# A change to a kernel

A Trainium2 kernel in Tile. Each change is traced through the code before it is run; then its result is given, and at the end why.

## The inputs

The reference program's inputs, by name, type and shape:

~~~text
x: float32 [4, 256, 256]
ctx_1024: float32 [4, 4096, 256]
L0_xattn_Wq1: float32 [256, 512]
L0_xattn_Wk1: float32 [256, 512]
L0_xattn_Wv1: float32 [256, 512]
L0_xattn_Wk2: float32 [256, 512]
L0_xattn_Wv2: float32 [256, 512]
L0_xattn_Wo: float32 [512, 256]
L0_xattn_bo: float32 [256]
L0_attn_ln_w: float32 [256]
L0_attn_ln_b: float32 [256]
L0_attn_r_w1: float32 [256, 128]
L0_attn_r_b1: float32 [128]
L0_attn_r_w2: float32 [128, 1]
L0_attn_r_b2: float32 [1]
L0_attn_Wq: float32 [256, 256]
L0_attn_bq: float32 [256]
L0_attn_Wk: float32 [256, 256]
L0_attn_bk: float32 [256]
L0_attn_Wv: float32 [256, 256]
L0_attn_bv: float32 [256]
L0_attn_Wo: float32 [256, 256]
L0_attn_bo: float32 [256]
L0_attn_in_w: float32 [256, 1024]
L0_attn_conv_w: float32 [512, 4]
L0_attn_conv_b: float32 [512]
L0_attn_xproj_w: float32 [512, 48]
L0_attn_dt_w: float32 [16, 512]
L0_attn_dt_b: float32 [512]
L0_attn_A_log: float32 [512, 16]
L0_attn_Dp: float32 [512]
L0_attn_out_w: float32 [512, 256]
L0_ffn_router_w: float32 [8, 256]
L0_ffn_w_gate: float32 [8, 512, 256]
L0_ffn_w_up: float32 [8, 512, 256]
L0_ffn_w_down: float32 [8, 256, 512]
~~~

## The kernel

This version passes the check below. Parts that the changes do not touch are left out, as marked.

~~~python
from contextlib import ExitStack
import concourse.bass as bass
import concourse.tile as tile
from concourse import mybir
from concourse.masks import make_identity
from concourse._compat import with_exitstack
F32 = mybir.dt.float32
AF = mybir.ActivationFunctionType
ALU = mybir.AluOpType
AX = mybir.AxisListType
PSUM = bass.MemoryType.PSUM
P = 128
B, T, D = 4, 256, 256
S = 4096
NT = B * T // P
KD = D // P
H, HD = 8, 64
INNER = H * HD
NKEY = S + T
AH, AHD = 16, 16
KTOP = T // 4
NBOT = T - KTOP
DIN, DS, DC, DTR = 512, 16, 4, 16
NDT = DIN // P
NSS = B * NBOT
E, HID = 8, 512
NHC = HID // P
EPS = 1e-5
def bc(ap, axis, n):
    ap = ap.unsqueeze(axis)
    shape = list(ap.shape)
    shape[axis] = n
    return ap.to_broadcast(shape)
@with_exitstack
def perceiver_layer(ctx: ExitStack, tc: tile.TileContext, a: dict, out: bass.AP):
    nc = tc.nc
    const = ctx.enter_context(tc.tile_pool(name="const", bufs=1))
    resid = ctx.enter_context(tc.tile_pool(name="resid", bufs=1))
    small = ctx.enter_context(tc.tile_pool(name="small", bufs=2))
    x_sb = resid.tile([P, NT, D], F32, name="x_sb")
    nc.sync.dma_start(out=x_sb, in_=a["x"].rearrange("b (h p) d -> p (b h) d", p=P))
    ident = const.tile([P, P], F32, name="ident")
    make_identity(nc, ident)
    ones = const.tile([P, P], F32, name="ones")
    nc.gpsimd.memset(ones, 1.0)
    eps_t = const.tile([P, 1], F32, name="eps_t")
    nc.gpsimd.memset(eps_t, EPS)
    def row_bc(name):
        t = const.tile([P, D], F32, name=f"{name}_bc")
        nc.scalar.dma_start(out=t, in_=a[name].partition_broadcast(P))
        return t
    def col(pool, name, n):
        t = pool.tile([P, n], F32, name=f"{name}_col")
        nc.scalar.dma_start(out=t, in_=a[name].rearrange("(c p) -> p c", p=P))
        return t
    def rows(pool, name, n, m, q=None):
        t = pool.tile([P, n, m], F32, name=f"{name}_sb")
        (q or nc.scalar).dma_start(out=t, in_=a[name].rearrange("(c p) m -> p c m", p=P))
        return t
    ln_w = row_bc("ln_w")
    ln_b = row_bc("ln_b")
    bv_bc = row_bc("bv")
    abo_bc = row_bc("abo")
    r_w1 = rows(const, "r_w1", KD, P)
    r_w2 = rows(const, "r_w2", 1, 1)
    r_b1 = col(const, "r_b1", 1)
    r_b2 = const.tile([P, 1], F32, name="r_b2_bc")
    nc.scalar.dma_start(out=r_b2, in_=a["r_b2"].partition_broadcast(P))
    def layernorm(dst, src):
        mv = small.tile([P, NT, 2], F32, name="mv")
        for t in range(NT):
            st = small.tile([P, 6], F32, name="st")
            nc.vector.bn_stats(out=st, in_=src[:, t, :])
            nc.vector.bn_aggr(out=mv[:, t, :], in_=st)
        rs = small.tile([P, NT], F32, name="rs")
        nc.scalar.activation(rs, mv[:, :, 1], AF.Sqrt, bias=eps_t)
        nc.vector.reciprocal(rs, rs)
        for t in range(NT):
            nc.vector.tensor_scalar(
                out=dst[:, t, :], in0=src[:, t, :], scalar1=mv[:, t, 0:1],
                scalar2=rs[:, t : t + 1], op0=ALU.subtract, op1=ALU.mult,
            )
    def transpose_tokens(psp, tag, dst, src):
        for c in range(KD):
            for t0 in range(0, NT, 4):
                pt = psp.tile([P, 512], F32, tag=tag, name="ptok")
                for j in range(4):
                    nc.tensor.transpose(
                        pt[:, j * P : (j + 1) * P], src[:, t0 + j, c * P : (c + 1) * P], ident
                    )
                nc.scalar.copy(dst[:, c, t0 * P : (t0 + 4) * P], pt)
    QK = NKEY // 4
    SQ = S // 4
    CK = 512
    NCH = S // CK
    OFF = 149
    PIECES = ((0, 363), (363, 875), (875, QK))
    NHP = H // 2
    NG = B * NHP
    NJ = QK // 32
    with ExitStack() as s1:
        xs = s1.enter_context(tc.tile_pool(name="xs", bufs=1))
        ctp = s1.enter_context(tc.tile_pool(name="xctx", bufs=4))
        wk = s1.enter_context(tc.tile_pool(name="xwk", bufs=2))
        ps_s = s1.enter_context(tc.tile_pool(name="ps_s", bufs=1, space=PSUM))
        ps_o = s1.enter_context(tc.tile_pool(name="ps_o", bufs=1, space=PSUM))
        ps_m = s1.enter_context(tc.tile_pool(name="ps_m", bufs=1, space=PSUM))
        def load_weights(G):
            hp = G % NHP
            t = wk.tile([P, 5, KD, P], F32, tag="wh", name="wh")
            for i, name in enumerate(("wq1", "wk2", "wv2", "wk1", "wv1")):
                nc.sync.dma_start(
                    out=t[:, i],
                    in_=a[name].rearrange("(c p) m -> p c m", p=P)[:, :, hp * P : (hp + 1) * P],
                )
            return t
        def load_ctx(b, g):
            t = ctp.tile([P, KD, CK], F32, tag="ctx", name="ctx")
            nc.sync.dma_start(
                out=t,
                in_=a["ctxT"][b].rearrange("(c p) k -> p c k", p=P)[:, :, g * CK : (g + 1) * CK],
            )
            return t
        weights = {0: load_weights(0)}
        wo = xs.tile([P, NHC, D], F32, name="xwo_sb")
        bo_bc = row_bc("xbo")
        x1T = xs.tile([P, KD, NT * P], F32, name="x1T")
        x1 = wk.tile([P, NT, D], F32, tag="pt0", name="x1")
        layernorm(x1, x_sb)
        transpose_tokens(ps_m, "m", x1T, x1)
        nc.gpsimd.tensor_tensor(x_sb, x_sb, bc(bo_bc, 1, NT), ALU.add)
        dm = xs.tile([P, 32], F32, name="dm")
        nc.vector.tensor_reduce(
            out=dm, in_=ident.rearrange("p (c i) -> p i c", c=4), axis=AX.X, op=ALU.add
        )
        kts, qTs, vts, sus, sps, nbs, pts, pos, aos, lss = ({} for _ in range(10))
        m2s, nms = {}, {}
        def keys_out(G, k0, ps):
            n = ps.shape[1] // 4
            nc.scalar.copy(
                kts[G][:, :, k0 : k0 + n].rearrange("p q (k i) -> p q k i", i=32),
                ps.rearrange("p (k q i) -> p q k i", q=4, i=32),
            )
        def k_chunk(G, g):
            b = G // NHP
            if g == 0:
                kts[G] = wk.tile([P, 4, QK], F32, tag="kt", name="kt")
            ct = load_ctx(b, g)
            ps = ps_m.tile([P, 512], F32, tag="m", name="psk")
            for c in range(KD):
                nc.tensor.matmul(
                    ps, weights[G][:, 1, c, :], ct[:, c, :],
                    start=(c == 0), stop=(c == KD - 1),
                )
            keys_out(G, g * (CK // 4), ps)
        def k_self(G):
            tok = slice(G // NHP * T, (G // NHP + 1) * T)
            ps = ps_m.tile([P, 512], F32, tag="m", name="psks")
            for i, w in ((0, 3), (1, 0)):
                for c in range(KD):
                    nc.tensor.matmul(
                        ps[:, i * T : (i + 1) * T], weights[G][:, w, c, :], x1T[:, c, tok],
                        start=(c == 0), stop=(c == KD - 1),
                    )
            keys_out(G, SQ, ps[:, :T])
            qTs[G] = wk.tile([P, T], F32, tag="qT", name="qT")
            nc.scalar.activation(qTs[G], ps[:, T:], AF.Copy, scale=HD ** -0.5)
        def v_chunk(G, g):
            b = G // NHP
            n = 4 if g < NCH else 2
            v = wk.tile([P, 4, P], F32, tag="v", name="v", bufs=NCH + 1)
            ps = ps_m.tile([P, 512], F32, tag="m", name="psv")
            if g < NCH:
                ct = load_ctx(b, g)
            for i in range(n):
                for c in range(KD):
                    if g < NCH:
                        lhsT, w = ct[:, c, i * P : (i + 1) * P], 2
                    else:
                        lhsT, w = x1T[:, c, b * T + i * P : b * T + (i + 1) * P], 4
                    nc.tensor.matmul(
                        ps[:, i * P : (i + 1) * P], lhsT, weights[G][:, w, c, :],
                        start=(c == 0), stop=(c == KD - 1),
                    )
            nc.scalar.copy(
                v[:, :n, :].rearrange("p k d -> p (k d)"), ps[:, : n * P]
            )
            vts[G, g] = v
        def scores(n):
            G, s = divmod(n, 8)
            sus[n] = [
                ps_s.tile([P, 3 * 512], F32, tag=f"s{j}", name=f"su{j}") for j in range(2)
            ]
            for lo, hi in PIECES:
                for q in range(4):
                    for j in range(2):
                        r = slice(j * HD, (j + 1) * HD)
                        nc.tensor.matmul(
                            sus[n][j][q * 32 : (q + 1) * 32, OFF + lo : OFF + hi],
                            qTs[G][r, s * 32 : (s + 1) * 32], kts[G][r, q, lo:hi],
                            start=True, stop=True,
                        )
        def copy_max(n):
            nms[n] = wk.tile([P, 2], F32, tag="nm", name="nm")
            sps[n] = [
                wk.tile([P, QK], F32, tag=f"sp{j}", name=f"sp{j}") for j in range(2)
            ]
            for j in range(2):
                nc.vector.tensor_scalar(
                    out=sps[n][j], in0=sus[n][j][:, OFF : OFF + QK], scalar1=1.0, scalar2=None,
                    op0=ALU.mult, op1=ALU.max, accum_out=nms[n][:, j : j + 1],
                )
        def stat_turn(n):
            st = sus[n][1][:2, OFF + QK : OFF + QK + P]
            nc.tensor.transpose(st, nms[n], ident)
            m2s[n] = wk.tile([2, 32], F32, tag="m2", name="m2")
            nc.vector.tensor_reduce(
                out=m2s[n], in_=st.rearrange("p (q i) -> p i q", q=4), axis=AX.X, op=ALU.max,
                negate=True,
            )
        def stat_back(n):
            st = sus[n][1][:, OFF + QK + P : OFF + QK + P + 2]
            for q in range(4):
                nc.tensor.matmul(
                    st[q * 32 : (q + 1) * 32, :], m2s[n], ident[:2, :2], start=True, stop=True,
                )
            nbs[n] = wk.tile([P, 2], F32, tag="nb", name="nb")
            nc.vector.tensor_copy(nbs[n], st)
        def exps(n):
            G, s = divmod(n, 8)
            b, hp = divmod(G, NHP)
            if n % 32 == 0:
                lss[b] = wk.tile([P, NHP, 8, 2], F32, tag="ls", name="ls")
            for j in range(2):
                nc.scalar.activation(
                    sps[n][j], sps[n][j], AF.Exp, bias=nbs[n][:, j : j + 1],
                    accum_out=lss[b][:, hp, s, j : j + 1],
                )
        def turn(n, j):
            m, i = divmod(n, 4)
            if i == 0:
                pts[m, j] = wk.tile([P, 4, QK], F32, tag=f"pt{j}", name=f"pt{j}")
            nc.vector.transpose(pts[m, j][:, i, :], sps[n][j])
        def values(m, j0, j1):
            if j0 == 0:
                pos[m] = ps_o.tile([P, P], F32, tag="o", name="po")
            for k in range(j0, j1):
                for j in range(2):
                    nc.tensor.matmul(
                        pos[m][j * HD : (j + 1) * HD, :],
                        vts[m // 2, k // 4][:, k % 4, j * HD : (j + 1) * HD],
                        pts[m, j][:, :, k * 32 : (k + 1) * 32],
                        start=(k == 0), stop=(k == NJ - 1),
                    )
            if j1 == NJ:
                G, half = divmod(m, 2)
                b, hp = divmod(G, NHP)
                if m % 8 == 0:
                    aos[b] = wk.tile([P, NHP, T], F32, tag="ao", name="ao", bufs=1)
                nc.vector.tensor_copy(aos[b][:, hp, half * P : (half + 1) * P], pos[m])
                if m % 8 == 7:
                    later.extend(finish_batch(b))
        def finish_batch(b):
            def sums():
                ps = ps_m.tile([P, 512], F32, tag="m", name="psl")
                nc.tensor.matmul(
                    ps[:32, :64], dm, lss[b].rearrange("p h s j -> p (h s j)"),
                    start=True, stop=True,
                )
                rl = wk.tile([32, NHP, 8, 2], F32, tag="rl", name="rl", bufs=1)
                nc.vector.reciprocal(rl.rearrange("p h s j -> p (h s j)"), ps[:32, :64])
                lss[b] = rl
            def scale(hp):
                dg = wk.tile([32, 2, 8, 32], F32, tag="dg", name="dg", bufs=1)
                for j in range(2):
                    nc.gpsimd.tensor_tensor(
                        dg[:, j], bc(lss[b][:, hp, :, j], 2, 32), bc(dm[:32, :], 1, 8), ALU.mult
                    )
                ps = ps_m.tile([P, 512], F32, tag="m", name="psr")
                for j in range(2):
                    nc.tensor.matmul(
                        ps[j * HD : (j + 1) * HD, :T], ones[:32, :HD],
                        dg[:, j].rearrange("p s i -> p (s i)"), start=True, stop=True,
                    )
                nc.vector.tensor_tensor(aos[b][:, hp, :], aos[b][:, hp, :], ps[:, :T], ALU.mult)
            def project(half):
                ps = ps_m.tile([P, 512], F32, tag="m", name="psx")
                for hp in range(NHP):
                    nc.tensor.matmul(
                        ps[:, :D], aos[b][:, hp, half * P : (half + 1) * P], wo[:, hp, :],
                        start=(hp == 0), stop=(hp == NHP - 1),
                    )
                t = 2 * b + half
                nc.vector.tensor_tensor(x_sb[:, t, :], x_sb[:, t, :], ps[:, :D], ALU.add)
            yield sums
            for hp in range(NHP):
                yield lambda hp=hp: scale(hp)
            for half in range(2):
                yield lambda half=half: project(half)
        later = []
        with tc.manual_schedule():
            for g in range(NCH):
                k_chunk(0, g)
            k_self(0)
            nc.sync.dma_start(out=wo, in_=a["xwo"].rearrange("(c p) m -> p c m", p=P))
            N = 8 * NG
            for n in range(N + 5):
                G, s = divmod(n, 8)
                if n < N:
                    scores(n)
                if 1 <= n <= N:
                    exps(n - 1)
                if n < N:
                    copy_max(n)
                chunks = []
                if s == 0 and G + 1 < NG:
                    weights[G + 1] = load_weights(G + 1)
                    chunks = [lambda: k_chunk(G + 1, 0), lambda: k_chunk(G + 1, 1)]
                elif 1 <= s <= 4 and G < NG:
                    chunks = [lambda: v_chunk(G, 2 * s - 2), lambda: v_chunk(G, 2 * s - 1)]
                    if s == 4:
                        chunks.append(lambda: v_chunk(G, NCH))
                elif s >= 5 and G + 1 < NG:
                    chunks = [
                        lambda: k_chunk(G + 1, 2 * s - 8), lambda: k_chunk(G + 1, 2 * s - 7)
                    ]
                    if s == 7:
                        chunks.append(lambda: k_self(G + 1))
                m, p = divmod(n - 5, 4)
                if n >= 5:
                    values(m, 8 * p, 8 * p + 4)
                if chunks:
                    chunks[0]()
                if n >= 5:
                    values(m, 8 * p + 4, 8 * p + 8 if p < 3 else NJ)
                if n < N:
                    stat_turn(n)
                if 1 <= n <= N:
                    turn(n - 1, 0)
                for f in chunks[1:]:
                    f()
                if n < N:
                    stat_back(n)
                if 1 <= n <= N:
                    turn(n - 1, 1)
                for _ in range(min(2, len(later))):
                    later.pop(0)()
            for f in later:
                f()
    w2p = ctx.enter_context(tc.tile_pool(name="w2p", bufs=1))
    awq = rows(w2p, "awq", KD, D)
    awk = rows(w2p, "awk", KD, D)
    awv = rows(w2p, "awv", KD, D)
    awo = rows(w2p, "awo", KD, D)
    bq = col(w2p, "bq", KD)
    bk = col(w2p, "bk", KD)
    in_w = rows(w2p, "in_w", KD, 2 * DIN)
    out_w = rows(w2p, "out_w", NDT, D)
    conv_w = rows(w2p, "conv_w", NDT, DC)
    conv_b = col(w2p, "conv_b", NDT)
    xproj = rows(w2p, "xproj_w", NDT, DTR + 2 * DS)
    dt_w = w2p.tile([DTR, DIN], F32, name="dt_w_sb")
    nc.scalar.dma_start(out=dt_w, in_=a["dt_w"])
    dt_b = col(w2p, "dt_b", NDT)
    amat = rows(w2p, "A_log", NDT, DS)
    dp = col(w2p, "Dp", NDT)
    nc.scalar.activation(amat, amat, AF.Exp)
    nc.vector.tensor_scalar_mul(amat, amat, -1.0)
    with ExitStack() as s2:
        keep = s2.enter_context(tc.tile_pool(name="keep", bufs=1))
        ps_a = s2.enter_context(tc.tile_pool(name="ps_a", bufs=2, space=PSUM))
        ps_b = s2.enter_context(tc.tile_pool(name="ps_b", bufs=2, space=PSUM))
        ps_y = s2.enter_context(tc.tile_pool(name="ps_y", bufs=2, space=PSUM))
        uT = keep.tile([P, KD, NSS], F32, name="uT")
        aT = keep.tile([P, KD, B * KTOP], F32, name="aT")
        permT = keep.tile([P, NT, T], F32, name="permT")
        dsort = keep.tile([P, NT, D], F32, name="dsort")
        with tc.tile_pool(name="gate", bufs=1) as gp:
            xn = gp.tile([P, NT, D], F32, name="xn")
            layernorm(xn, x_sb)
            nc.gpsimd.tensor_tensor(x_sb, x_sb, xn, ALU.add)
            xn2 = gp.tile([P, NT, D], F32, name="xn2")
            layernorm(xn2, xn)
            nc.vector.tensor_tensor(xn2, xn2, bc(ln_w, 1, NT), ALU.mult)
            nc.vector.tensor_tensor(xn2, xn2, bc(ln_b, 1, NT), ALU.add)
            xnT = gp.tile([P, KD, NT * P], F32, name="xnT")
            transpose_tokens(ps_b, "b", xnT, xn2)
            hT = gp.tile([P, NT * P], F32, name="hT")
            ps = ps_a.tile([P, 2, 512], F32, tag="a", name="psh")
            for n in range(2):
                for c in range(KD):
                    nc.tensor.matmul(
                        ps[:, n, :], r_w1[:, c, :], xnT[:, c, n * 512 : (n + 1) * 512],
                        start=(c == 0), stop=(c == KD - 1),
                    )
            nc.scalar.activation(
                hT.rearrange("p (n m) -> p n m", n=2), ps, AF.Gelu_apprx_tanh, bias=r_b1
            )
            w2b = gp.tile([P, P], F32, name="w2b")
            nc.vector.tensor_copy(w2b, r_w2[:, 0, :].to_broadcast([P, P]))
            srow = gp.tile([P, B, T], F32, name="srow")
            ps = ps_a.tile([P, 2, 512], F32, tag="a", name="pssc")
# ... lines 403 to 406 left out
            nc.vector.tensor_scalar_add(
                srow.rearrange("p b t -> p (b t)"), ps.rearrange("p n m -> p (n m)"), r_b2
            )
            diag = gp.tile([P, NT, P], F32, name="diag")
            nc.vector.tensor_tensor(
                diag, srow.rearrange("p b (h j) -> p (b h) j", h=2), bc(ident, 1, NT), ALU.mult
            )
            scol = gp.tile([P, B, 2], F32, name="scol")
            nc.vector.tensor_reduce(
                out=scol.rearrange("p b h -> p (b h)"), in_=diag, axis=AX.X, op=ALU.add
            )
            rank = gp.tile([P, B, 2], F32, name="rank")
            for h in range(2):
                lower = gp.tile([P, T], F32, tag="lower", name="lower", bufs=2)
                nc.gpsimd.memset(lower, 1.0)
                nc.gpsimd.affine_select(
                    out=lower, in_=lower, compare_op=ALU.is_gt, fill=0.0,
                    base=h * P, pattern=[[-1, T]], channel_multiplier=1,
                )
                sc = bc(scol[:, :, h], 2, T)
                gt = gp.tile([P, B, T], F32, tag="gt", name="gt", bufs=2)
                eq = gp.tile([P, B, T], F32, tag="eq", name="eq", bufs=2)
                nc.vector.tensor_tensor(gt, srow, sc, ALU.is_gt)
                nc.vector.tensor_tensor(eq, srow, sc, ALU.is_equal)
                nc.vector.tensor_tensor(eq, eq, bc(lower, 1, B), ALU.mult)
                nc.vector.tensor_tensor(gt, gt, eq, ALU.add)
                nc.vector.tensor_reduce(out=rank[:, :, h], in_=gt, axis=AX.X, op=ALU.add)
            top = gp.tile([P, B, 2], F32, name="top")
            nc.vector.tensor_scalar(
                out=top, in0=rank, scalar1=float(KTOP), scalar2=None, op0=ALU.is_lt
            )
            tri = gp.tile([P, P], F32, name="tri")
            nc.gpsimd.affine_select(
                out=tri, in_=ones, compare_op=ALU.is_gt, fill=0.0, base=0,
                pattern=[[1, P]], channel_multiplier=-1,
            )
            ps = ps_b.tile([P, 512], F32, tag="b", name="psn")
# ... lines 444 to 447 left out
            cnt = gp.tile([P, B, 2], F32, name="cnt")
            nc.vector.tensor_copy(cnt.rearrange("p b h -> p (b h)"), ps[:, 0:NT])
            nc.vector.tensor_tensor(cnt[:, :, 1], cnt[:, :, 1], ps[:, NT : NT + B], ALU.add)
            tokid = gp.tile([P, B, 2], F32, name="tokid")
            nc.gpsimd.iota(
                tokid, pattern=[[0, B], [P, 2]], base=0, channel_multiplier=1,
                allow_small_or_imprecise_dtypes=True,
            )
            low = gp.tile([P, B, 2], F32, name="low")
            nc.vector.tensor_tensor(low, tokid, cnt, ALU.subtract)
            pos = gp.tile([P, B, 2], F32, name="pos")
            nc.vector.tensor_scalar_add(pos, cnt, float(NBOT))
            nc.vector.tensor_tensor(pos, pos, low, ALU.subtract)
            nc.vector.tensor_tensor(pos, pos, top, ALU.mult)
            nc.vector.tensor_tensor(pos, pos, low, ALU.add)
            posid = gp.tile([P, T], F32, name="posid")
            nc.gpsimd.iota(
                posid, pattern=[[1, T]], base=0, channel_multiplier=0,
                allow_small_or_imprecise_dtypes=True,
            )
            perm = gp.tile([P, NT, T], F32, name="perm")
            nc.vector.tensor_tensor(
                perm, bc(posid, 1, NT), bc(pos.rearrange("p b h -> p (b h)"), 2, T), ALU.is_equal
            )
            for b in range(B):
                ps = ps_b.tile([P, 512], F32, tag="b", name="psg")
# ... lines 474 to 481 left out
                nc.vector.tensor_copy(uT[:, :, b * NBOT : (b + 1) * NBOT], v[:, :, :NBOT])
                nc.scalar.copy(aT[:, :, b * KTOP : (b + 1) * KTOP], v[:, :, NBOT:])
                pt = ps_b.tile([P, 512], F32, tag="b", name="pspt")
                for q in range(2):
                    for h in range(2):
                        nc.tensor.transpose(
                            pt[:, q * T + h * P : q * T + (h + 1) * P],
                            perm[:, 2 * b + h, q * P : (q + 1) * P], ident,
                        )
                nc.scalar.copy(
                    permT[:, 2 * b : 2 * b + 2, :].rearrange("p q t -> p (q t)"), pt
                )
        with tc.tile_pool(name="att", bufs=1) as ap_, tc.tile_pool(name="att2", bufs=2) as ap2:
            hm1 = ap_.tile([P, 8], F32, name="hm1")
            hmask = ap_.tile([P, 8], F32, name="hmask")
            nc.gpsimd.affine_select(
                out=hm1, in_=ones[:, :8], compare_op=ALU.is_ge, fill=0.0, base=0,
                pattern=[[-AHD, 8]], channel_multiplier=1,
            )
            nc.gpsimd.affine_select(
                out=hmask, in_=hm1, compare_op=ALU.is_gt, fill=0.0, base=AHD,
                pattern=[[AHD, 8]], channel_multiplier=-1,
            )
            qa = ap_.tile([P, KD, T], F32, name="qa")
            ka = ap_.tile([P, KD, T], F32, name="ka")
            for dst, wt, bias, s in ((qa, awq, bq, AHD ** -0.5), (ka, awk, bk, 1.0)):
                ps = ps_b.tile([P, 512], F32, tag="b", name="psqk")
# ... lines 509 to 514 left out
                for m in range(KD):
                    nc.vector.tensor_scalar(
                        out=dst[:, m, :], in0=ps[:, m * T : (m + 1) * T],
                        scalar1=bias[:, m : m + 1], scalar2=s, op0=ALU.add, op1=ALU.mult,
                    )
            vbd = []
            for b in range(B):
                v = ap_.tile([P, AH // 2, 2, AHD], F32, name=f"vbd{b}")
                nc.gpsimd.memset(v, 0.0)
                ps = ps_b.tile([P, 512], F32, tag="b", name="psva")
                for j in range(2):
                    r = slice(j * KTOP, (j + 1) * KTOP)
                    for c in range(KD):
                        nc.tensor.matmul(
# ... lines 529 to 531 left out
                for j in range(2):
                    r = slice(j * KTOP, (j + 1) * KTOP)
                    nc.vector.tensor_tensor(
                        v[r, :, j, :],
                        ps[r, :D].rearrange("p (a j d) -> p a j d", j=2, d=AHD)[:, :, j, :],
                        bv_bc[r, :].rearrange("p (a j d) -> p a j d", j=2, d=AHD)[:, :, j, :],
                        ALU.add,
                    )
                vbd.append(v)
            for bp in range(B // 2):
                ps = ps_a.tile([P, 2, 512], F32, tag="a", name="psas")
                for j in range(2):
                    b = 2 * bp + j
                    for m in range(KD):
                        kbd = ap2.tile([P, 8, KTOP], F32, tag="kbd", name="kbd")
                        nc.vector.tensor_tensor(
                            kbd, bc(ka[:, m, b * KTOP : (b + 1) * KTOP], 1, 8),
                            bc(hmask, 2, KTOP), ALU.mult,
                        )
                        nc.tensor.matmul(
# ... lines 552 to 556 left out
                mx = ap2.tile([P, AH], F32, name="amx")
                nc.vector.tensor_reduce(out=mx, in_=sv, axis=AX.X, op=ALU.max)
                pa = ap2.tile([P, AH, KTOP], F32, name="pa")
                nc.vector.tensor_tensor(pa, sv, bc(mx, 2, KTOP), ALU.subtract)
                nc.scalar.activation(pa, pa, AF.Exp)
                sm = ap2.tile([P, AH], F32, name="asm")
                nc.vector.tensor_reduce(out=sm, in_=pa, axis=AX.X, op=ALU.add)
                nc.vector.reciprocal(sm, sm)
                pt = ps_a.tile([P, 2, 512], F32, tag="a", name="psat")
                paf = pa.rearrange("p h k -> p (h k)")
                for i in range(AH // 2):
                    nc.tensor.transpose(
                        pt[:, i // 4, (i % 4) * P : (i % 4 + 1) * P],
                        paf[:, i * P : (i + 1) * P], ident,
                    )
                paT = ap2.tile([P, AH // 2, P], F32, name="paT")
# ... lines 573 to 575 left out
                po = ps_b.tile([P, 512], F32, tag="b", name="psao")
# ... lines 577 to 584 left out
                oa = ap2.tile([P, AH, AHD], F32, name="oa")
# ... lines 586 to 589 left out
                pt = ps_b.tile([P, 512], F32, tag="b", name="psoT")
# ... lines 591 to 594 left out
                oaT = ap2.tile([P, KD, P], F32, name="oaT")
                nc.scalar.copy(oaT.rearrange("p c q -> p (c q)"), pt[:, : KD * P])
                for j in range(2):
                    b = 2 * bp + j
                    pd = ps_b.tile([P, 512], F32, tag="b", name="psad")
# ... lines 600 to 608 left out
        with ExitStack() as s3:
            sp = s3.enter_context(tc.tile_pool(name="ssm", bufs=1))
            xc = sp.tile([P, NDT, NSS], F32, name="xc")
            zs = sp.tile([P, NDT, NSS], F32, name="zs")
            delta = sp.tile([P, NDT, NSS], F32, name="delta")
            projT = sp.tile([DTR + 2 * DS, NSS], F32, name="projT")
            sel = sp.tile([DTR + 2 * DS, 2 * DS, P], F32, name="sel")
# ... lines 616 to 620 left out
            HS = NSS // 2
            def halves(t):
                return t.rearrange("p (n m) -> p n m", n=2)
            with tc.tile_pool(name="pre", bufs=2) as pre:
                def in_proj(m):
                    ps = ps_a.tile([P, 2, 512], F32, tag="a", name="psin")
                    for n in range(2):
                        for c in range(KD):
                            nc.tensor.matmul(
                                ps[:, n, :HS], in_w[:, c, m * P : (m + 1) * P],
                                uT[:, c, n * HS : (n + 1) * HS],
                                start=(c == 0), stop=(c == KD - 1),
                            )
                    return ps
                for m in range(NDT):
                    ps = in_proj(m)
                    xi = pre.tile([P, B, DC - 1 + NBOT], F32, name="xi")
# ... lines 638 to 642 left out
                    acc = pre.tile([P, B, NBOT], F32, name="acc")
# ... lines 644 to 658 left out
                ps = ps_a.tile([P, 2, 512], F32, tag="a", name="pspr")
# ... lines 660 to 667 left out
                ev = pre.tile([P, NDT, NSS], F32, name="ev", bufs=1)
                for m in range(NDT):
                    ps = ps_a.tile([P, 2, 512], F32, tag="a", name="psdt")
# ... lines 671 to 685 left out
            bcp = s3.enter_context(tc.tile_pool(name="bcp", bufs=1))
            grp = s3.enter_context(tc.tile_pool(name="grp", bufs=2))
            SG = 4
            for bh in range(2):
                cols = slice(bh * HS, (bh + 1) * HS)
                bcs = []
                for o, name in ((0, "bb"), (DS, "cb")):
                    t = bcp.tile([P, DS, HS], F32, name=name)
                    for s in range(0, DS, 2):
                        ps = ps_a.tile([P, 2, 512], F32, tag="a", name="psbc")
# ... lines 696 to 703 left out
                for m in range(NDT):
                    du = grp.tile([P, HS], F32, name="du")
                    nc.vector.tensor_tensor(du, delta[:, m, cols], xc[:, m, cols], ALU.mult)
                    py = ps_y.tile([P, 512], F32, tag="y", name="py")
                    for s0 in range(0, DS, SG):
                        da = grp.tile([P, SG, HS], F32, name="da")
# ... lines 710 to 717 left out
                        db = grp.tile([P, SG, HS], F32, name="db")
# ... lines 719 to 721 left out
                        hs = grp.tile([P, SG, HS], F32, name="hs")
# ... lines 723 to 734 left out
                    yv = grp.tile([P, HS], F32, name="yv", bufs=1)
# ... lines 736 to 740 left out
                for b in (2 * bh, 2 * bh + 1):
                    for q, n in ((0, P), (1, NBOT - P)):
                        pd = ps_b.tile([P, 512], F32, tag="b", name="pssd")
# ... lines 744 to 750 left out
                    for h in range(2):
                        pd = ps_b.tile([P, 512], F32, tag="b", name="psback")
# ... lines 753 to 760 left out
    with ExitStack() as s4:
        fp = s4.enter_context(tc.tile_pool(name="ffn", bufs=1))
        fw = s4.enter_context(tc.tile_pool(name="ffw", bufs=3))
        fk = s4.enter_context(tc.tile_pool(name="ffk", bufs=3))
        ps_g = s4.enter_context(tc.tile_pool(name="ps_g", bufs=2, space=PSUM))
        ps_u = s4.enter_context(tc.tile_pool(name="ps_u", bufs=2, space=PSUM))
        ps_d = s4.enter_context(tc.tile_pool(name="ps_d", bufs=3, space=PSUM))
        def load_expert(e):
            ts = []
            for name, n, m in (("gateT", KD, HID), ("upT", KD, HID), ("downT", NHC, D)):
                t = fw.tile([P, n, m], F32, tag=name, name=name)
                nc.sync.dma_start(out=t, in_=a[name][e].rearrange("(c p) m -> p c m", p=P))
                ts.append(t)
            return ts
        experts = [load_expert(0)]
        routerT = rows(fp, "routerT", KD, E, nc.sync)
        x4T = fp.tile([P, KD, NT * P], F32, name="x4T")
        x4 = fp.tile([P, NT, D], F32, name="x4")
        layernorm(x4, x_sb)
        transpose_tokens(ps_d, "d", x4T, x4)
        lg = fp.tile([P, NT, E], F32, name="lg")
        ps = ps_d.tile([P, 512], F32, tag="d", name="pslg")
# ... lines 783 to 789 left out
        before = fp.tile([P, E, E], F32, name="before")
# ... lines 791 to 795 left out
        comb = fp.tile([P, NT, E], F32, name="comb")
        rk = fp.tile([P, NT, E], F32, name="rk")
        for t in range(NT):
            gt = fk.tile([P, E, E], F32, name="gt8")
            eq = fk.tile([P, E, E], F32, name="eq8")
# ... lines 801 to 807 left out
        mx = fp.tile([P, NT], F32, name="fmx")
# ... lines 809 to 812 left out
        sm = fp.tile([P, NT], F32, name="fsm")
# ... lines 814 to 817 left out
        for e in range(E):
# ... lines 819 to 821 left out
            hT = fp.tile([P, NHC, NT * P], F32, tag="hT", name="hTe", bufs=2)
            for n in range(2):
                nn = slice(n * 512, (n + 1) * 512)
                for m in range(NHC):
                    pg = ps_g.tile([P, 512], F32, tag="g", name="pg")
                    pu = ps_u.tile([P, 512], F32, tag="u", name="pu")
# ... lines 828 to 833 left out
                    sg = fk.tile([P, 512], F32, name="sg")
                    nc.scalar.activation(sg, pg, AF.Silu)
                    nc.vector.tensor_tensor(hT[:, m, nn], sg, pu, ALU.mult)
            for t in range(NT):
                pd = ps_d.tile([P, 512], F32, tag="d", name="pde")
# ... lines 839 to 847 left out
                if e == E - 1:
                    nc.sync.dma_start(out=outr[:, t, :], in_=x_sb[:, t, :])
def _layout(i):
    x, f = "L0_xattn_", "L0_attn_"
    r = {
# ... lines 853 to 868 left out
def kernel(**inputs):
# ... lines 870 to 874 left out
    for name, v in _layout({k: np.asarray(v) for k, v in inputs.items()}).items():
        v = np.ascontiguousarray(v)
        arrays[f"in_{name}"] = v
        args[name] = nc.dram_tensor(
            f"in_{name}", v.shape, mybir.dt.from_np(v.dtype), kind="ExternalInput"
        ).ap()
    out = nc.dram_tensor("out", (B, T, D), F32, kind="ExternalOutput").ap()
# ... lines 882 to 885 left out
~~~

## The check

Each version is built for the chip and then run in the instruction-level simulator with its race detector on. The run must end, and the outputs must be finite and agree with the reference within bounds. A version can fail by a data race, a semaphore race, a deadlock, NaN or inf, wrong values, a read of memory that it has not written, or a refusal by the build. The simulator fills memory that was never written with NaN and refuses most reads of bytes that still belong to an earlier tile. Tile gives a tile its slot at its first write; tiles of one tag take their slots in the order in which the code first writes them, while other ready work may be reordered; a deadlock over slots is found when the kernel is built.

## Change 1, to the kernel above

~~~diff
--- before.py
+++ after.py
@@ -38,7 +38,6 @@
     resid = ctx.enter_context(tc.tile_pool(name="resid", bufs=1))
     small = ctx.enter_context(tc.tile_pool(name="small", bufs=2))
     x_sb = resid.tile([P, NT, D], F32, name="x_sb")
-    nc.sync.dma_start(out=x_sb, in_=a["x"].rearrange("b (h p) d -> p (b h) d", p=P))
     ident = const.tile([P, P], F32, name="ident")
     make_identity(nc, ident)
     ones = const.tile([P, P], F32, name="ones")
@@ -57,25 +56,26 @@
         t = pool.tile([P, n, m], F32, name=f"{name}_sb")
         (q or nc.scalar).dma_start(out=t, in_=a[name].rearrange("(c p) m -> p c m", p=P))
         return t
-    ln_w = row_bc("ln_w")
-    ln_b = row_bc("ln_b")
-    bv_bc = row_bc("bv")
-    abo_bc = row_bc("abo")
-    r_w1 = rows(const, "r_w1", KD, P)
-    r_w2 = rows(const, "r_w2", 1, 1)
-    r_b1 = col(const, "r_b1", 1)
-    r_b2 = const.tile([P, 1], F32, name="r_b2_bc")
-    nc.scalar.dma_start(out=r_b2, in_=a["r_b2"].partition_broadcast(P))
+    cs = {}
+    def load_rows():
+        for name in ("ln_w", "ln_b", "bv", "abo"):
+            cs[name] = row_bc(name)
+        cs["r_w1"] = rows(const, "r_w1", KD, P)
+        cs["r_w2"] = rows(const, "r_w2", 1, 1)
+        cs["r_b1"] = col(const, "r_b1", 1)
+        t = cs["r_b2"] = const.tile([P, 1], F32, name="r_b2_bc")
+        nc.scalar.dma_start(out=t, in_=a["r_b2"].partition_broadcast(P))
     def layernorm(dst, src):
-        mv = small.tile([P, NT, 2], F32, name="mv")
-        for t in range(NT):
+        n = src.shape[1]
+        mv = small.tile([P, n, 2], F32, name=f"mv{n}")
+        for t in range(n):
             st = small.tile([P, 6], F32, name="st")
             nc.vector.bn_stats(out=st, in_=src[:, t, :])
             nc.vector.bn_aggr(out=mv[:, t, :], in_=st)
-        rs = small.tile([P, NT], F32, name="rs")
+        rs = small.tile([P, n], F32, name=f"rs{n}")
         nc.scalar.activation(rs, mv[:, :, 1], AF.Sqrt, bias=eps_t)
         nc.vector.reciprocal(rs, rs)
-        for t in range(NT):
+        for t in range(n):
             nc.vector.tensor_scalar(
                 out=dst[:, t, :], in0=src[:, t, :], scalar1=mv[:, t, 0:1],
                 scalar2=rs[:, t : t + 1], op0=ALU.subtract, op1=ALU.mult,
@@ -103,8 +103,7 @@
         ctp = s1.enter_context(tc.tile_pool(name="xctx", bufs=4))
         wk = s1.enter_context(tc.tile_pool(name="xwk", bufs=2))
         ps_s = s1.enter_context(tc.tile_pool(name="ps_s", bufs=1, space=PSUM))
-        ps_o = s1.enter_context(tc.tile_pool(name="ps_o", bufs=1, space=PSUM))
-        ps_m = s1.enter_context(tc.tile_pool(name="ps_m", bufs=1, space=PSUM))
+        ps_m = s1.enter_context(tc.tile_pool(name="ps_m", bufs=2, space=PSUM))
         def load_weights(G):
             hp = G % NHP
             t = wk.tile([P, 5, KD, P], F32, tag="wh", name="wh")
@@ -122,17 +121,35 @@
             )
             return t
         weights = {0: load_weights(0)}
+        for b in range(B):
+            nc.scalar.dma_start(
+                out=x_sb[:, 2 * b : 2 * b + 2, :],
+                in_=a["x"][b].rearrange("(h p) d -> p h d", p=P),
+            )
+        bo_bc = row_bc("xbo")
         wo = xs.tile([P, NHC, D], F32, name="xwo_sb")
-        bo_bc = row_bc("xbo")
-        x1T = xs.tile([P, KD, NT * P], F32, name="x1T")
-        x1 = wk.tile([P, NT, D], F32, tag="pt0", name="x1")
-        layernorm(x1, x_sb)
-        transpose_tokens(ps_m, "m", x1T, x1)
-        nc.gpsimd.tensor_tensor(x_sb, x_sb, bc(bo_bc, 1, NT), ALU.add)
+        nc.scalar.dma_start(out=wo, in_=a["xwo"].rearrange("(c p) m -> p c m", p=P))
+        load_rows()
         dm = xs.tile([P, 32], F32, name="dm")
         nc.vector.tensor_reduce(
             out=dm, in_=ident.rearrange("p (c i) -> p i c", c=4), axis=AX.X, op=ALU.add
         )
+        x1Ts, x1s = {}, {}
+        def norm(b):
+            x1s[b] = wk.tile([P, 2, D], F32, tag="x1", name="x1", bufs=1)
+            xb = x_sb[:, 2 * b : 2 * b + 2, :]
+            layernorm(x1s[b], xb)
+            nc.gpsimd.tensor_tensor(xb, xb, bc(bo_bc, 1, 2), ALU.add)
+        def turn_x(b):
+            x1Ts[b] = wk.tile([P, KD, T], F32, tag="x1T", name="x1T")
+            ps = ps_m.tile([P, 512], F32, tag="m", name="psx1")
+            for c in range(KD):
+                for h in range(2):
+                    nc.tensor.transpose(
+                        ps[:, c * T + h * P : c * T + (h + 1) * P],
+                        x1s[b][:, h, c * P : (c + 1) * P], ident,
+                    )
+            nc.scalar.copy(x1Ts[b].rearrange("p c t -> p (c t)"), ps)
         kts, qTs, vts, sus, sps, nbs, pts, pos, aos, lss = ({} for _ in range(10))
         m2s, nms = {}, {}
         def keys_out(G, k0, ps):
@@ -143,7 +160,7 @@
             )
         def k_chunk(G, g):
             b = G // NHP
-            if g == 0:
+            if G not in kts:
                 kts[G] = wk.tile([P, 4, QK], F32, tag="kt", name="kt")
             ct = load_ctx(b, g)
             ps = ps_m.tile([P, 512], F32, tag="m", name="psk")
@@ -154,12 +171,14 @@
                 )
             keys_out(G, g * (CK // 4), ps)
         def k_self(G):
-            tok = slice(G // NHP * T, (G // NHP + 1) * T)
+            x1T = x1Ts[G // NHP]
+            if G not in kts:
+                kts[G] = wk.tile([P, 4, QK], F32, tag="kt", name="kt")
             ps = ps_m.tile([P, 512], F32, tag="m", name="psks")
             for i, w in ((0, 3), (1, 0)):
                 for c in range(KD):
                     nc.tensor.matmul(
-                        ps[:, i * T : (i + 1) * T], weights[G][:, w, c, :], x1T[:, c, tok],
+                        ps[:, i * T : (i + 1) * T], weights[G][:, w, c, :], x1T[:, c, :],
                         start=(c == 0), stop=(c == KD - 1),
                     )
             keys_out(G, SQ, ps[:, :T])
@@ -177,7 +196,7 @@
                     if g < NCH:
                         lhsT, w = ct[:, c, i * P : (i + 1) * P], 2
                     else:
-                        lhsT, w = x1T[:, c, b * T + i * P : b * T + (i + 1) * P], 4
+                        lhsT, w = x1Ts[b][:, c, i * P : (i + 1) * P], 4
                     nc.tensor.matmul(
                         ps[:, i * P : (i + 1) * P], lhsT, weights[G][:, w, c, :],
                         start=(c == 0), stop=(c == KD - 1),
@@ -239,11 +258,11 @@
         def turn(n, j):
             m, i = divmod(n, 4)
             if i == 0:
-                pts[m, j] = wk.tile([P, 4, QK], F32, tag=f"pt{j}", name=f"pt{j}")
+                pts[m, j] = wk.tile([P, 4, QK], F32, tag=f"pt{j}", name=f"pt{j}", bufs=1)
             nc.vector.transpose(pts[m, j][:, i, :], sps[n][j])
         def values(m, j0, j1):
             if j0 == 0:
-                pos[m] = ps_o.tile([P, P], F32, tag="o", name="po")
+                pos[m] = ps_m.tile([P, P], F32, tag="m", name="po")
             for k in range(j0, j1):
                 for j in range(2):
                     nc.tensor.matmul(
@@ -257,7 +276,7 @@
                 b, hp = divmod(G, NHP)
                 if m % 8 == 0:
                     aos[b] = wk.tile([P, NHP, T], F32, tag="ao", name="ao", bufs=1)
-                nc.vector.tensor_copy(aos[b][:, hp, half * P : (half + 1) * P], pos[m])
+                nc.scalar.copy(aos[b][:, hp, half * P : (half + 1) * P], pos[m])
                 if m % 8 == 7:
                     later.extend(finish_batch(b))
         def finish_batch(b):
@@ -299,54 +318,73 @@
                 yield lambda half=half: project(half)
         later = []
         with tc.manual_schedule():
-            for g in range(NCH):
+            k_chunk(0, 0)
+            norm(0)
+            for g in range(1, NCH):
                 k_chunk(0, g)
+                if g == 4:
+                    turn_x(0)
             k_self(0)
-            nc.sync.dma_start(out=wo, in_=a["xwo"].rearrange("(c p) m -> p c m", p=P))
             N = 8 * NG
-            for n in range(N + 5):
+            for n in range(N + 2):
                 G, s = divmod(n, 8)
-                if n < N:
+                new, old = n < N, 1 <= n <= N
+                pieces = []
+                if s % 4 == 1:
+                    m = n // 4 - 1
+                    if m >= 0:
+                        pieces = [
+                            lambda i=i: values(m, i, min(i + 12, NJ)) for i in range(0, NJ, 12)
+                        ]
+                elif 2 <= s <= 4 and G < NG:
+                    pieces = [
+                        lambda g=g: v_chunk(G, g) for g in range(3 * s - 6, 3 * s - 3)
+                    ]
+                elif G + 1 < NG:
+                    if s == 0:
+                        weights[G + 1] = load_weights(G + 1)
+                    i = {0: 0, 6: 1, 7: 2}[s]
+                    pieces = [
+                        lambda g=g: k_chunk(G + 1, g - 1) if g else k_self(G + 1)
+                        for g in range(3 * i, 3 * i + 3)
+                    ]
+                pieces = [f for f in pieces] + [lambda: None] * (3 - len(pieces))
+                if new:
                     scores(n)
-                if 1 <= n <= N:
+                if old:
                     exps(n - 1)
-                if n < N:
+                if new:
                     copy_max(n)
-                chunks = []
-                if s == 0 and G + 1 < NG:
-                    weights[G + 1] = load_weights(G + 1)
-                    chunks = [lambda: k_chunk(G + 1, 0), lambda: k_chunk(G + 1, 1)]
-                elif 1 <= s <= 4 and G < NG:
-                    chunks = [lambda: v_chunk(G, 2 * s - 2), lambda: v_chunk(G, 2 * s - 1)]
-                    if s == 4:
-                        chunks.append(lambda: v_chunk(G, NCH))
-                elif s >= 5 and G + 1 < NG:
-                    chunks = [
-                        lambda: k_chunk(G + 1, 2 * s - 8), lambda: k_chunk(G + 1, 2 * s - 7)
-                    ]
-                    if s == 7:
-                        chunks.append(lambda: k_self(G + 1))
-                m, p = divmod(n - 5, 4)
-                if n >= 5:
-                    values(m, 8 * p, 8 * p + 4)
-                if chunks:
-                    chunks[0]()
-                if n >= 5:
-                    values(m, 8 * p + 4, 8 * p + 8 if p < 3 else NJ)
-                if n < N:
+                pieces[0]()
+                if s % 4 != 1:
+                    pieces[1]()
+                    if old:
+                        turn(n - 1, 0)
+                if new:
                     stat_turn(n)
-                if 1 <= n <= N:
-                    turn(n - 1, 0)
-                for f in chunks[1:]:
-                    f()
-                if n < N:
+                if s % 4 == 1:
+                    pieces[1]()
+                elif old:
+                    turn(n - 1, 1)
+                if s % 4 != 1:
+                    pieces[2]()
+                if new:
                     stat_back(n)
-                if 1 <= n <= N:
-                    turn(n - 1, 1)
+                if s % 4 == 1:
+                    pieces[2]()
+                    if old:
+                        turn(n - 1, 0)
+                        turn(n - 1, 1)
+                if n % 32 == 8 and n + 32 < N:
+                    norm(n // 32 + 1)
+                if n % 32 == 10 and n + 32 < N:
+                    turn_x(n // 32 + 1)
                 for _ in range(min(2, len(later))):
                     later.pop(0)()
             for f in later:
                 f()
+    ln_w, ln_b, bv_bc, abo_bc = (cs[k] for k in ("ln_w", "ln_b", "bv", "abo"))
+    r_w1, r_w2, r_b1, r_b2 = (cs[k] for k in ("r_w1", "r_w2", "r_b1", "r_b2"))
     w2p = ctx.enter_context(tc.tile_pool(name="w2p", bufs=1))
     awq = rows(w2p, "awq", KD, D)
     awk = rows(w2p, "awk", KD, D)
~~~

### Trace

1. Hunks in order.
 - The `x` load leaves the sync queue and becomes four per-batch scalar-queue loads.
 - The constant loads move into `load_rows`, with handles in `cs`.
 - `layernorm` takes its length from `src.shape[1]`; tiles become `mv2`/`mv8` and `rs2`/`rs8`.
 - `ps_o` goes; `ps_m` gets `bufs=2`.
 - `x1T` becomes per-batch tiles (tag `x1T`, 2 slots), and `x1` a tag with 1 slot, through `norm` and `turn_x`.
 - `k_chunk` and `k_self` create `kts[G]` on demand.
 - `pt0`/`pt1` drop to 1 slot; `po` moves to tag `m`; its copy moves to ScalarE.
 - The main loop is rewritten into three pieces per trip, with `N + 2` trips. The constants get their names back after `s1`.

2. Space. `ps_s` has tags `s0` and `s1` of 3*512 fp32, three banks each, so six. `ps_m` has two slots of one bank. The sum is 8 banks, all that a partition has. In SBUF each `pt` tile is 4*1088*4 = 17408 bytes, so two slots saved are 34816 bytes. `x1T` goes from 8192 to 2*2048, and `x1` adds 2048. Stage one shrinks.

3. Setup order. Is `x_sb` written before `norm(0)` reads it? The loop `for b in range(B)` fills `x_sb[:, 2*b:2*b+2, :]` for b = 0..3, all eight token blocks, before the schedule starts. The old pattern `p (b h) d` puts block (b, h) at 2b+h, and so does the new one. `eps_t` and `ident` are written earlier. `bo_bc` and `wo` are loaded before the schedule too. `load_rows` runs before `cs` is read after `s1`, and all eight names are bound before `r_w1` is first used in the gate stage. The tiles keep distinct `name=` values.

4. `norm(b)` computes statistics and writes `x1s[b]` from `xb`, then adds `bo_bc` into `xb` on gpsimd. Could the add precede the reads? Both touch the same tile, and Tile orders the write after the reads. GpSimd's operands are SBUF, so they are legal. `project` adds to `x_sb` for batch b much later: batch 0 after n = 33, while `norm(1)` is at n = 8, `norm(2)` at 40 and `norm(3)` at 72. At n = 104, `n + 32 < N` is 136 < 128, false, so no fifth `norm`.

5. `turn_x(b)` writes four fp32 transposes of 128 columns into one bank: columns c*256 + h*128, 512 in all. The Trainium skill's PSUM page says that `first_mm` clears bits and not data, so four finished transposes survive together. ScalarE then copies 512 columns to `[P, 2, 256]`; the shapes match.

6. Who fills `x1Ts` before it is read? `turn_x(0)` comes after g = 4, ahead of `k_self(0)`. The first use of batch 1 is `k_self(4)` at G = 3, s = 0, n = 24; `turn_x(1)` was at n = 10. Batch 2 is first used at n = 56, written at 42; batch 3 at n = 88, written at 74. Slots: `turn_x(2)` at 42 needs batch 0's slot, last read by `v_chunk(3, 8)` at n = 28. `turn_x(3)` at 74 needs batch 1's, last read at n = 60. `x1` with one slot: `norm(1)` follows `turn_x(0)`, and each later `norm` follows the previous `turn_x`.

7. Key pieces. At s = 0, i = 0: g = 0,1,2 give `k_self`, chunks 0 and 1. At s = 6, chunks 2,3,4; at s = 7, chunks 5,6,7. Together 1024 + 64 = 1088 columns per quarter, complete before `scores(8(G+1))`. Can the lookup `{0: 0, 6: 1, 7: 2}[s]` miss? s = 1 and 5 take the first branch and s = 2..4 the second for G < 16; at n = 128 the test `G + 1 < NG` is false. No miss. `kt`, `qT` and `wh` with two slots: each tile for G+1 starts at n = 8G, while those for G-1 end at `scores(8G-1)` or, for the weights, at `v_chunk(G-1, 8)`.

8. Lambdas: `g=g` and `i=i` are bound; `G` and `m` are late, but every piece is called in its own trip, before the next `divmod`. That closes late binding.

9. Value pieces. NJ is 1088/32 = 34, so the ranges are 0..12, 12..24, 24..34. At n = 5, m = 0; at n = 9, m = 1; at n = 129, m = 31, the last. n = 1 gives m = -1 and three empty pieces. V chunks at s = 2,3,4 are 0..2, 3..5, 6..8, all before s = 5. With nine `v` slots, `v_chunk(G+1, 0)` at n = 8G+10 follows `values(2G+1)` at 8G+9. Chunk 8 fills two blocks, and k = 32, 33 read exactly those.

10. Does one `pt` slot deadlock? `pts[m, j]` is first written by `turn(4m, j)` in trip 4m+1. There s % 4 is 1, and both turns stand after `pieces[2]`, the end of `values(m-1)`. For m = 1, n = 5: values(0) finishes, then `turn(4, 0)`. In the other trips `turn` appends columns to the live tile: `turn(3, *)` at n = 4 completes m = 0 before n = 5. At n = 128 both turns of 127 run, before values(31).

11. Can `po` in tag `m` block the ring? During s % 4 == 1 the three pieces are all values, and the statistics use the `sus` banks, so no other `m` tile is allocated while `po` is open. It ends with `nc.scalar.copy`, a legal PSUM read into SBUF. Only then does `later` take `m` tiles. The two halves of `po` cover partitions 0–63 and 64–127, different quadrants, so the PSUM page's independence of accumulation groups holds.

12. Tag `ao`, one slot. Batch 0 finishes at n = 33 and seven closures join `later`, popped two per trip: 33, 34, 35, then `project(1)` at 36. `aos[1]` is first written at the end of values(8), n = 37. The margin is one trip, but program order closes it. `ls` has two slots: `exps(32)` takes the second at n = 33, and `sums` reads the first in the same trip. `rl` ends at 35 and is next taken at 65.

13. Score buffers. `scores(n)` overwrites `sus` after `stat_back(n-1)` and the copy to `nbs`. `sp` with two slots: `copy_max(n)` needs `sps[n-2]` freed, and its turns are in trip n-1 at either placement. `exps(n-1)` precedes both turns of n-1 in every trip. `stat_turn` then `stat_back` keep their order, with the `m2s` reduction between them.

14. Across the engines, each wait, slot releases included, points to something earlier in the written order, so in-order queues form no cycle. `layernorm(xn, x_sb)` later still gets n = 8.

15. Weighing: no fault was found. The riskiest new access is the reuse of the single `pt` slot by `turn(4m, j)`, closed by placing both turns after `pieces[2]()` when `s % 4 == 1`; next is the single `ao` slot, clear by one trip. The forecast is that the check passes.

Verdict before the run: it passes the check (chance of passing: 91 in 100).

### Result

The version passed the check. It also gave the right result on a Trainium2 chip.

## Why change 1 passed

A near version deadlocked:

~~~text
DeadlockException: Deadlock detected!
Tile ao_3397 (needed by I-3398, InstTensorCopy from kernel.py::279) is waiting for a slot of tag 'ao' (without tag= or offset=, a tile's tag is its name) of pool 'xwk' (bufs=1); all of that tag's slots are held by ao_669.
Tile psk_3451 (needed by I-3452, InstMatmult from kernel.py::168) is waiting for a slot of tag 'm' of pool 'ps_m' (bufs=2); all of that tag's slots are held by po_3319, psk_3445.
Tile ctx_3528 (needed by I-3529, InstDMACopy from kernel.py::118) is waiting for a slot of tag 'ctx' (without tag= or offset=, a tile's tag is its name) of pool 'xctx' (bufs=4); all of that tag's slots are held by ctx_3449, ctx_3460, ctx_3511, ctx_3517.
[cut]
~~~

From that version to this one:

~~~diff
--- before.py
+++ after.py
@@ -380,5 +380,5 @@
                 if n % 32 == 10 and n + 32 < N:
                     turn_x(n // 32 + 1)
-                if later:
+                for _ in range(min(2, len(later))):
                     later.pop(0)()
             for f in later:
~~~

The near version, one line away, breaks at the single `ao` slot. When `values(7)` ends at n = 33, `finish_batch(0)` puts seven closures in `later`: one `sums`, four `scale`, two `project`. Six of them use `aos[0]`. `values(8)` ends at n = 37 and there first writes `aos[1]`, before that trip's pops.

With `for _ in range(min(2, len(later)))` the pops fall 2, 2, 2, 1 over n = 33 to 36, so `project(1)` is written one trip before the new tile.

The near version's `if later:` pops one per trip: 33 to 39. At n = 37 `scale(3)` and both `project` calls still stand behind the copy that needs their slot. That fits the message: `ao_3397`, needed by I-3398, waits for `ao_669`. The open `po_3319` likely belongs to the same `values` call, its evacuation being that copy. It holds one `m` slot and `psk_3451` waits for that tag; the waits on `m` and `ctx` are likely consequences.

The deciding rule comes from the code's `bufs=1`, its `tc.manual_schedule()` and the message: where the written order is fixed on every engine, a tile's slot must be freed by uses that do not stand behind the next tile's first write or behind work that waits for it. The two-per-trip line also stands in the starting kernel, whose `aos` writes are likewise four trips after the batch ends.

The trace in hindsight. Step 12 decided it: seven closures, two per trip, `project(1)` at 36 against `aos[1]` at 37. Recounted, these hold, as do `sums` at 33 and the next `rl` at 65. Step 15 ranks the `pt` slot above `ao`; the near run shows that `ao` is a place one line away from failing, though nothing shows which is riskier overall. Step 14 asserts that all waits point backwards without listing them; the pass of build and simulator settles that for slots, and the right result on the chip is a separate observation. No step rested on left-out lines.

To carry over. When deferred work drains from a list while a loop moves on, count the trips until the next first write of a single-slot tag and check that the last deferred use of the old tile is written before it.
